# A change to a kernel

A Trainium2 kernel in raw Bass. Each change is traced through the code before it is run; then its result is given, and at the end why.

## The inputs

The reference program's inputs, by name, type and shape:

~~~text
x: float32 [8, 128, 128]
ctx_768: float32 [8, 77, 96]
L0_xattn_q_w: float32 [128, 128]
L0_xattn_q_b: float32 [128]
L0_xattn_kv_w: float32 [96, 256]
L0_xattn_kv_b: float32 [256]
L0_xattn_proj_w: float32 [128, 128]
L0_xattn_proj_b: float32 [128]
L0_ffn_norm_scale: float32 [128]
L0_ffn_wg: float32 [128, 16]
L0_ffn_bg: float32 [16]
L0_ffn_w1: float32 [16, 128, 256]
L0_ffn_b1: float32 [16, 256]
L0_ffn_w2: float32 [16, 128, 128]
L0_ffn_b2: float32 [16, 128]
L1_xattn_Wq: float32 [128, 1024]
L1_xattn_Wk: float32 [96, 1024]
L1_xattn_Wv: float32 [96, 1024]
L1_xattn_Wo: float32 [1024, 128]
L1_xattn_bo: float32 [128]
L1_ffn_Wr: float32 [128, 8]
L1_ffn_br: float32 [8]
L1_ffn_W1: float32 [8, 128, 512]
L1_ffn_b1: float32 [8, 512]
L1_ffn_W2: float32 [8, 512, 128]
L1_ffn_b2: float32 [8, 128]
~~~

## The kernel

This version passes the check below. Parts that the changes do not touch are left out, as marked.

~~~python
from contextlib import ExitStack
import numpy as np
import concourse.bass as bass
from concourse import mybir
ALU = mybir.AluOpType
ACT = mybir.ActivationFunctionType
F32 = mybir.dt.float32
I32 = mybir.dt.int32
U32 = mybir.dt.uint32
AX_X = mybir.AxisListType.X
B = 8
T = 128
D = 128
M = 77
DC = 96
NH = 16
HD = (8, 64)
VW = 32
NG = 4
GH = NH // NG
GM = GH * M
E = (16, 8)
TOPK = (4, 1)
REGION = 8
UNIT = (2, 1)
CAND = tuple(REGION // u for u in UNIT)
UNITS = tuple(B * TOPK[n] // UNIT[n] + E[n] for n in range(2))
EXTRA = UNITS[0] - E[0] - 1
LEAD = 8
ORDER = [("fixed", e) for e in range(LEAD)]
for _n in range(E[0] - LEAD):
    ORDER += [("extra", _n), ("fixed", LEAD + _n)]
ORDER += [("extra", _n) for _n in range(E[0] - LEAD, EXTRA)]
EXTRA_1 = B * T // 128 - 1
ORDER_1 = [("fixed", e) for e in range(E[1])] + [("extra", n) for n in range(EXTRA_1)]
NT = (EXTRA, EXTRA_1)
RES = ((0, 4), (4, 8), (8, 10), (10, 13), (13, 16))
FF = (128, 512)
WCOL = (2 * 128 + 128 + 2, 512 + 512 + 4 + 128)
EPS = 1e-5
WARM = (9, 8)
SLOT_WARM = 2
RAW = B - 2
BOTH = ((0, 7), (1, 0), (1, 6))
LOOP_WARM = (6, 6)
LIMIT = 7.0
ALPHA = 1.702
GATE_LIMIT = float(np.float32(LIMIT / (1.0 + np.exp(-ALPHA * LIMIT))))
RING = 4
NOWHERE = float(B * T)
LAG_H, LAG_HS, LAG_Y = (2, 1), 3, (4, 2)
META = 8
ROW = D + META
C_ID = 0
C_QB = C_ID + 128
C_KB = C_QB + 1
C_HEAD = C_KB + 2
C_NH = C_HEAD + 4
C_FIRST = C_NH + 1
C_LT = C_FIRST
C_ONE = C_LT + 128
C_IOTA = C_ONE + 128
C_RB = C_IOTA + 48
C_PL = C_RB + 16
C_PL_W = 3 + 16
C_RS = C_PL + 2 * C_PL_W
C_SUM = C_RS + 16
C_STD = C_SUM + 128
C_TOK = C_STD + 2
C_PAD = C_TOK + B
C_ALL = C_PAD + len(ORDER_1)
def shape_constants(q_b, kv_b):
    c = np.zeros((128, C_ALL), np.float32)
    c[:, C_QB] = q_b
    c[:, C_KB:C_KB + 2] = kv_b.reshape(2, 128).T
    p = np.arange(128)
    c[:, C_ID:C_ID + 128] = np.eye(128)
    c[:, C_LT:C_LT + 128] = p[:, None] < p[None, :]
    c[:, C_ONE:C_ONE + 128] = 1
    c[:, C_IOTA:C_IOTA + 48] = np.arange(48)
    c[:, C_HEAD:C_HEAD + 4] = (p[:, None] % 32) // 8 == np.arange(4)[None, :]
    c[0, C_RB:C_RB + 16] = np.arange(16) * REGION * 128
    for layer in range(2):
        o = C_PL + layer * C_PL_W
        e, t = p // CAND[layer], p % CAND[layer]
        c[:, o] = np.where(t == 0, 1e9, 128 * UNIT[layer] * t + REGION * 128 * e)
        c[:, o + 1] = REGION * e + UNIT[layer] * t - REGION * E[layer]
        c[:, o + 2] = e
        c[:, o + 3:o + 3 + E[layer]] = 128 * UNIT[layer] * (e[:, None] < np.arange(E[layer])[None, :])
    c[:, C_RS:C_RS + 16] = 256 * (np.arange(16) - 15)
    c[:, C_NH] = -0.5
    c[:, C_STD:C_STD + 2] = 0.5, -0.5
    c[:, C_PAD:C_PAD + len(ORDER_1)] = 128 * np.arange(len(ORDER_1)) + p[:, None]
    c[:, C_TOK:C_TOK + B] = 128 * np.arange(B) + p[:, None] - NOWHERE
    for j in range(GH):
        c[:, C_SUM + 40 * j:C_SUM + 40 * j + 8] = 1
    return c
def head_rows():
    c = np.zeros((128, GH, M), np.float32)
    for p in range(128):
        if p % 32 < GH:
            c[p, p % 32] = 1
    return c
FIRST = ((0, 1), (1, 4), (4, 8))
K0_BANK = ("T0", "T1", "T0")
XT0_BANK = ("S2", "M", "M")
Q0_BANK = ("S3", "O", "M")
KEYS_T = ("S2", "S3", "T0", "T1")
BANK = ({"xnT": "M", "u": "O", "logits": "M", "proj": "M", "rank": "M"},
        {"xnT": "O", "pv": "OM", "logits": "O", "proj": "M", "rank": "O"})
LAST = {("xnT", 0, 0): "T0", ("xnT", 1, 0): "T0", ("rank", 4, 0): "S0", ("xnT", 5, 0): "S1", ("logits", 5, 0): "S0", ("pv", 7, 1): "S2", ("proj", 7, 0): "S3",
        ("rank", 5, 0): "S0", ("xnT", 6, 0): "S1", ("logits", 6, 0): "M", ("xnT", 7, 0): "T0", ("rank", 6, 0): "S1",
        ("logits", 7, 0): "T1", ("rank", 7, 0): "S0"}
def bank_of(what, layer, b, n=0):
    if layer and (what, b, n) in LAST:
        return LAST[what, b, n]
    return BANK[layer]["pv"][n] if what == "pv" else BANK[layer][what]
def values_in(b):
    return (2 * b + 4, 2 * b + 5) if 0 < b < 4 else ()
def extras_at(p):
    return [m for m in range(EXTRA) if RING + (3 * m + 1) // 2 == p]
def plan_banks():
    job, count, next_key = {}, {}, [0]
    def use(bank, *what):
        count[bank] = count.get(bank, 0) + 1
        job[(bank, *what)] = count[bank]
    for n in range(3):
        use(K0_BANK[n], "k0", n)
    use("O", "v0", 0)
    use("M", "v0", 1)
    use("S2", "xT0", 0)
    use("S3", "q0", 0)
    use("M", "xT0", 1)
    use("M", "vbias")
    use("O", "q0", 1)
    use("M", "xT0", 2)
    def scores(layer, b):
        for g in range(NG):
            use(f"S{g}", "scores", layer, b, g)
    def maps(half, part=range(8)):
        for c in part:
            for k in range(2):
                use(map_bank(half, c, k), "map", half, c, k)
    def values(start, count):
        for n in range(start, start + count):
            use(v1_bank(n), "v1", n)
    def product(what, layer, b, n=0):
        use(bank_of(what, layer, b, n), what, layer, b, n)
    def transposed(layer, b, g):
        use(f"T{g % 2}", "pT", layer, b, g)
    def key_products(count):
        for n in range(next_key[0], next_key[0] + count):
            use(key_bank(n), "k1", n)
        next_key[0] += count
    def attention_0():
        for i in range(B):
            use("S0", "scores", 0, i, 0)
            use("S2", "scores", 0, i, 1)
            if i == 2:
                use("M", "q0", 2)
            if 0 <= i - 3 < B - 4:
                product("rank", 0, i - 3)
            if 0 <= i - 1:
                product("u", 0, i - 1)
            if 0 <= i - 2:
                product("xnT", 0, i - 2)
            use("S0", "nmT", i)
            if 0 <= i - 2:
                product("logits", 0, i - 2)
            for g in range(NG):
                use(KEYS_T[g], "keysT", i, g)
            if i >= B - 2:
                product("rank", 0, i - 2)
            if 0 <= i - 1:
                product("proj", 0, i - 1)
        key_products(2)
        product("xnT", 0, B - 2)
        use("T1", "sums", B - 1)
        product("u", 0, B - 1)
        product("logits", 0, B - 2)
        product("rank", 0, B - 2)
        product("proj", 0, B - 1)
        key_products(1)
        product("xnT", 0, B - 1)
        key_products(1)
        product("logits", 0, B - 1)
        key_products(2)
        product("rank", 0, B - 1)
# ... lines 189 to 238 left out
    def fill_in(n):
        key_products(1)
        values(n, 1)
# ... lines 242 to 255 left out
    def base(layer):
        for n in range(2):
            use(f"T{n}", "gT", layer, n)
        for n in range(2):
            use(f"T{n}", "b2", layer, n)
# ... lines 261 to 267 left out
    def units_1():
        for p in range(len(ORDER_1)):
            use(f"T{p % 2}", "x1", p)
            use(hbank(p, 0), "h1", p, 0)
            use(hbank(p, 1), "h1", p, 1)
            use(ybank(p), "y1", p)
# ... lines 274 to 280 left out
def hbank(p, half):
    return f"S{2 * (p % 2) + half}"
def ybank(p):
    return ("O", "M")[p % 2]
def v1_bank(n):
    if n >= 12:
        return ("T0", "T1", "S0", "S1")[n - 12]
    return ("T1", "O")[n % 2] if n >= 6 else ("O", "M")[n % 2]
def map_bank(half, c, k):
    if half and c >= 6:
        return (("O", "M"), ("T0", "T1"))[c - 6][k]
    return (("S0", "S1"), ("S2", "S3"), ("T0", "T1"))[(8 * half + c) % 3][k]
def key_bank(n):
    return ("S0", "S1", "S2", "S3", "T0", "T1")[n % 6]
def build(nc, x, ctxT, cst, ind, q_w, kv_w, proj_w, proj_b, norm_s, wg, bg, wp0, b2_0,
# ... lines 296 to 298 left out
    xs_dram = nc.dram_tensor("dispatched", [rows, ROW], F32, kind="Internal").ap()
    ys_dram = nc.dram_tensor("expert_out", [len(ORDER) * UNIT[0] * 128, D], F32, kind="Internal").ap()
    out_rows = out.rearrange("b t d -> (b t) d")
    with ExitStack() as ctx:
        def sb(name, shape, dt=F32):
            return ctx.enter_context(nc.sbuf_tensor(name, shape, dt))
        def sem(name):
            return ctx.enter_context(nc.semaphore(name))
        bank_S = ctx.enter_context(nc.psum_tensor("bank_S", [128, NG, 512], F32))
        bank = {f"S{g}": bank_S[:, g, :] for g in range(NG)}
        bank |= {n: ctx.enter_context(nc.psum_tensor(f"bank_{n}", [128, 512], F32)) for n in ("T0", "T1", "O", "M")}
        filled = {n: sem(f"filled_{n}") for n in bank}
        freed = {n: sem(f"freed_{n}") for n in bank}
        C = sb("C", [128, C_ALL])
        ident = C[:, C_ID:C_ID + 128]
        before = C[:, C_LT:C_LT + 128]
        ones = C[:, C_ONE:C_ONE + 128]
        X = sb("X", [128, B, D])
        XB = sb("XB", [128, B, D])
        XR = sb("XR", [128, B, D])
        rows_in = sb("rows_in", [128, B, ROW])
        XN = rows_in[:, :, 0:D]
        row_data = rows_in[:, :, D:ROW]
        X2 = sb("X2", [128, B, D])
        XA = sb("XA", [128, B, D])
        ctx_sb = sb("ctx_sb", [DC, B * M])
        qw_sb = sb("qw_sb", [128, 128])
        qb_sb = C[:, C_QB:C_QB + 1]
        kvb_sb = C[:, C_KB:C_KB + 2]
        kbm = sb("kbm", [128, GH])
        vb_bc = sb("vb_bc", [128, 128])
        pbv = sb("pbv", [128, 128])
        pw_sb = sb("pw_sb", [128, 128])
        pb_sb = sb("pb_sb", [128, 128])
        ns_sb = sb("ns_sb", [128, 128])
        wg_sb = sb("wg_sb", [128, 16])
        bg_sb = sb("bg_sb", [128, 16])
        b20_sb = sb("b20_sb", [16, 128])
        Wq_sb = sb("Wq_sb", [128, 8, 128])
        Wk_sb = sb("Wk_sb", [DC, 1024])
        Wv_sb = sb("Wv_sb", [DC, 1024])
        Wo_sb = sb("Wo_sb", [128, 8, 128])
        bo_sb = sb("bo_sb", [128, 128])
        Wr_sb = sb("Wr_sb", [128, 8])
        br_sb = sb("br_sb", [128, 8])
        wr_l, br_l = (wg_sb, Wr_sb), (bg_sb, br_sb)
        K1 = sb("K1", [128, 8, B * M])
        late = sb("late", [128, B * NH * HD[1]])
        V1 = late[0:M, :].rearrange("p (b h d) -> p b h d", b=B, h=NH)
        wd = late[:, 0:EXTRA * WCOL[0]].rearrange("p (u c) -> p u c", c=WCOL[0])
        wd1 = late[:, 0:EXTRA_1 * WCOL[1]].rearrange("p (u c) -> p u c", c=WCOL[1])
        W = sb("W", [128, B * NH * M])
        A1 = W[:].rearrange("p (b h m) -> p b h m", b=B, h=NH)
        o_q = GH * B * M
        o_i = o_q + B * T
        o_kv = o_i + GM
        o_v = E[1] * WCOL[1] - B * NH * VW
        KX0 = W[:, 0:o_q].rearrange("p (j m) -> p j m", j=GH)
        QT0 = W[:, o_q:o_i]
        ind_sb = W[:, o_i:o_kv]
        kvw_sb = W[0:DC, o_kv:o_kv + 256]
        V0 = W[0:M, o_v:o_v + B * NH * VW].rearrange("p (b h d) -> p b h d", b=B, h=NH)
        w0 = W[:, 0:E[0] * WCOL[0]].rearrange("p (u c) -> p u c", c=WCOL[0])
        w1 = W[:, 0:E[1] * WCOL[1]].rearrange("p (u c) -> p u c", c=WCOL[1])
        XT1 = sb("XT1", [128, 128])
        loop_in = sb("loop_in", [128, max(8 * ROW + 1024, len(ORDER_1) * ROW)])
        XT0 = loop_in[:, 0:B * T]
        scratch = sb("scratch", [128, 2 * NG * GM])
        P = scratch[:].rearrange("p (s g c) -> p s g c", s=2, g=NG)
        PT = sb("PT", [M, NG, GH * 128])
        negmax = sb("negmax", [128, NG, GH])
        PT0 = (PT[:], scratch[0:M, 0:NG * GH * 128].rearrange("p (g c) -> p g c", g=NG))
        NM = sb("NM", [128, 2, NG, 32])
        NMT = sb("NMT", [128, 128])
        recip = sb("recip", [128, NG, GH])
        psum = sb("psum", [128, 2, NG, GH])
        RS = sb("RS", [128, 128])
        OS = sb("OS", [128, 2, NH * 64])
        OT = sb("OT", [128, 8, 128])
        XNT = sb("XNT", [128, 128])
        zeros = sb("zeros", [128, ROW])
        warm = sb("warm", [128, 512], mybir.dt.bfloat16)
        st6 = sb("st6", [128, B, 6])
        mv = sb("mv", [128, B, 2])
        var_eps = sb("var_eps", [128, B, 2])
        rstd = sb("rstd", [128, B, 2])
        res_a = sb("res_a", [128, B])
        res_b = sb("res_b", [128, B])
        lg = sb("lg", [128, B, 16])
        top8 = sb("top8", [128, B, 8])
        idx8 = sb("idx8", [128, 8], U32)
        which = sb("which", [128, B, 4])
        rank_in = sb("rank_in", [128, B, 4])
        row_base = sb("row_base", [128, B, 4])
        vdif = sb("vdif", [128, B, 8])
        vexp = sb("vexp", [128, B, 8])
        vsum = sb("vsum", [128, B])
        vrec = sb("vrec", [128, B])
        gates = sb("gates", [128, B, 4])
        hot = sb("hot", [128, B, 4, 16])
        mask = sb("mask", [128, B, 16])
        mcum = sb("mcum", [128, B, 16])
        prod = sb("prod", [128, 2, 4, 16])
        slot_u = sb("slot_u", [128, B, 4], U32)
        gfp = sb("gfp", [128, B, 4, 16])
        gf = sb("gf", [128, B, 16])
        mexp = sb("mexp", [128, 64])
        act_c = sb("act_c", [128, 1])
        act_bc = sb("act_bc", [128, 128])
        pos_c = sb("pos_c", [128, 1])
        ohj = sb("ohj", [128, 48])
        table = sb("table", [1, 96], I32)
        pad_row = sb("pad_row", [128, len(ORDER_1)])
        token = sb("token", [128, len(ORDER_1)], U32)
        region_shift = sb("region_shift", [128, 16])
        red = sb("red", [128, B, 4])
        yslot = sb("yslot", [128, B, 4], U32)
        gfT = OT[0:16, :, :].rearrange("p c t -> p (c t)")
        G = sb("G", [128, 2, 4, 128])
        xin = loop_in[:, 0:8 * ROW].rearrange("p (u d) -> p u d", d=ROW)
        xeT = loop_in[:, 8 * ROW:8 * ROW + 1024].rearrange("p (u t) -> p u t", t=128)
        xin_1 = loop_in[:, 0:len(ORDER_1) * ROW].rearrange("p (u d) -> p u d", d=ROW)
        row_in = xin_1[:, :, D:ROW]
        xeT_1 = OT[:, 0:RING, :]
        ha, hb = (scratch[:, 512 * n:512 * n + 512].rearrange("p (u t) -> p u t", u=4) for n in range(2))
        hs = OS[:, 0, :].rearrange("p (u t) -> p u t", u=8)
        h1 = (ha, hb)
        y_sum = scratch[:, 1024:1280].rearrange("p (n d) -> p n d", n=2)
        rows_out = hs
        yo = OS[:, 1, :].rearrange("p (u t) -> p u t", u=8)
        act_in = sb("act_in", [128, 1])
        ld_x = [sem(f"ld_x{n}") for n in range(len(FIRST))]
        ld_cst = sem("ld_cst")
        ld_rest = sem("ld_rest")
        ld_a = sem("ld_a")
        ld_b = sem("ld_b")
        ld_k = sem("ld_k")
        ld_c = sem("ld_c")
        dve_step = sem("dve_step")
        pool_step = sem("pool_step")
        ones_v = sem("ones_v")
        zero_set = sem("zero_set")
        warm_ready = sem("warm_ready")
        zeroed = [sem(f"zeroed{n}") for n in range(REGION + 1)]
        xb_ready = sem("xb_ready")
        ln_stats = sem("ln_stats")
        ln_rstd = sem("ln_rstd")
        xa_ready = sem("xa_ready")
        max_ready = sem("max_ready")
        p_ready = sem("p_ready")
        nm_zeroed = sem("nm_zeroed")
        kbm_ready = sem("kbm_ready")
        vb_ready = sem("vb_ready")
        xnp_ready = sem("xnp_ready")
        res_ready = sem("res_ready")
        residual = sem("residual")
        rt_stats = sem("rt_stats")
        rt_rstd = sem("rt_rstd")
        xn_ready = sem("xn_ready")
        vdif_ready = sem("vdif_ready")
        vexp_ready = sem("vexp_ready")
        mask_ready = sem("mask_ready")
        cum_ready = sem("cum_ready")
        raw_ready = sem("raw_ready")
        slot_ready = sem("slot_ready")
        scattered = [sem(f"scattered{n}") for n in range(2)]
        gf_ready = sem("gf_ready")
        mexp_ready = sem("mexp_ready")
        act_ready = sem("act_ready")
        ohj_ready = sem("ohj_ready")
        yslot_ready = sem("yslot_ready")
        base_ready = sem("base_ready")
        gathered = [sem(f"gathered{n}") for n in range(2)]
        gathered_first = [sem(f"gathered_first{k}") for k in range(TOPK[0])]
        combined = sem("combined")
        x_in = [[sem(f"x_in{n}_{q}") for q in range((RING, len(ORDER_1))[n])] for n in range(2)]
        w_in = [[sem(f"w_in{n}_{q}") for q in range(NT[n])] for n in range(2)]
        w_res = [sem(f"w_res{g}") for g in range(len(RES))]
        w_res1 = [sem(f"w_res1_{e}") for e in range(E[1])]
        token_set = sem("token_set")
        words_zeroed = sem("words_zeroed")
        dif_ready = sem("dif_ready")
        exp_ready = sem("exp_ready")
        gate_set = sem("gate_set")
        xr_ready = sem("xr_ready")
        row_ready = sem("row_ready")
        row_out = [sem(f"row_out{q}") for q in range(8)]
        bias_res = sem("bias_res")
        bias_dyn = sem("bias_dyn")
        gate_ready = sem("gate_ready")
        gate_cut = sem("gate_cut")
        hb_ready = sem("hb_ready")
        hs_ready = sem("hs_ready")
        y_out = [sem(f"y_out{q}") for q in range(RING)]
        def J(b, *what):
            return job[(b, *what)]
        def product(what, layer, b, n=0):
            bk = bank_of(what, layer, b, n)
            return bk, J(bk, what, layer, b, n)
        def chosen(layer, b):
            return hot[:, b, 0, 0:E[1]] if layer else mask[:, b, :]
        def count_before(b, e):
            return mcum[:, b - 1, 0:e] if b else C[:, C_RB:C_RB + e]
        def tbank(q):
            return f"T{q % 2}"
        def weights_of(p):
            kind, n = ORDER[p]
            return w0[:, n, :] if kind == "fixed" else wd[:, n, :]
        def weights_1(p):
            kind, n = ORDER_1[p]
            return w1[:, n, :] if kind == "fixed" else wd1[:, n, :]
        def res_group(e):
            return [g for g, (lo, hi) in enumerate(RES) if lo <= e < hi][0]
        block = ctx.enter_context(nc.Block())
        @block.sync
        def _(sp):
            xv = x.rearrange("b t d -> t b d")
            sp.dma_start(X[:, 0:1, :], xv[:, 0:1, :]).then_inc(ld_x[0], 16)
            sp.dma_start(qw_sb[:], q_w).then_inc(ld_a, 16)
            for n in (1, 2):
                lo, hi = FIRST[n]
                sp.dma_start(X[:, lo:hi, :], xv[:, lo:hi, :]).then_inc(ld_x[n], 16)
            sp.dma_start(pb_sb[:], proj_b.partition_broadcast(128)).then_inc(ld_b, 16)
            sp.dma_start(pw_sb[:], proj_w).then_inc(ld_b, 16)
            sp.dma_start(ns_sb[:], norm_s.partition_broadcast(128)).then_inc(ld_b, 16)
            sp.dma_start(wg_sb[:], wg).then_inc(ld_b, 16)
            sp.dma_start(bg_sb[:], bg.partition_broadcast(128)).then_inc(ld_b, 16)
            sp.dma_start(b20_sb[:], b2_0).then_inc(ld_b, 16)
            sp.wait_ge(zero_set, 1)
            xz = xs_dram[0:REGION * E[0] * 128, :].rearrange("(e r p) d -> r p e d", r=REGION, p=128)
            for r in range(REGION):
                sp.dma_start(xz[r], zeros[:, None, :].to_broadcast([128, E[0], ROW])).then_inc(zeroed[r], 16)
            sp.dma_start(xs_dram[REGION * E[0] * 128:rows, :].rearrange("(u p) d -> p u d", p=128),
                         zeros[:, None, :].to_broadcast([128, 2, ROW])).then_inc(zeroed[REGION], 16)
            sp.dma_start(Wk_sb[:], Wk).then_inc(ld_k, 16)
            sp.dma_start(Wv_sb[:], Wv).then_inc(ld_c, 16)
            sp.dma_start(Wq_sb[:], Wq).then_inc(ld_c, 16)
            sp.dma_start(Wo_sb[:], Wo).then_inc(ld_c, 16)
            sp.dma_start(bo_sb[:], bo.partition_broadcast(128)).then_inc(ld_c, 16)
            sp.dma_start(Wr_sb[:], Wr).then_inc(ld_c, 16)
            sp.dma_start(br_sb[:], br.partition_broadcast(128)).then_inc(ld_c, 16)
            for bk in KEYS_T:
                sp.wait_ge(filled[bk], J(bk, "keysT", B - 1, KEYS_T.index(bk)))
            for g, (lo, hi) in enumerate(RES):
                if hi * WCOL[0] > o_v:
                    sp.wait_ge(filled["O"], J("O", "u", 0, B - 1, 0))
                sp.dma_start(w0[:, lo:hi, :], wp0[lo:hi, :, :].rearrange("e p n -> p e n")).then_inc(w_res[g], 16)
            def load_extra(n):
                ex = sp.value_load(table[0:1, EXTRA + n:EXTRA + n + 1], min_val=0, max_val=E[0] - 1)
                sp.dma_start(wd[:, n, :], wp0[bass.ds(ex, 1), :, :].rearrange("e p n -> p (e n)"))\
                    .then_inc(w_in[0][n], 16)
            sp.wait_ge(scattered[0], 16 * B * TOPK[0])
            for p, (kind, n) in enumerate(ORDER):
                if p == RING:
                    sp.wait_ge(freed["O"], J("O", "table", 0))
                    sp.wait_ge(zeroed[REGION], 16)
                for m in extras_at(p):
                    load_extra(m)
                if p >= RING:
                    sp.wait_ge(filled[tbank(p)], J(tbank(p), "x0", p - RING))
                if kind == "fixed":
                    row = n * REGION * 128
                else:
                    row = sp.snap(sp.value_load(table[0:1, n:n + 1], min_val=0, max_val=REGION * E[0]) * 128)
                r = 2 * (p % RING)
                sp.dma_start(xin[:, r:r + 2, :], xs_dram[bass.ds(row, 256), :].rearrange("(p u) d -> p u d", u=2))\
                    .then_inc(x_in[0][p % RING], 16)
            for u in (len(ORDER) - 2, len(ORDER) - 1):
                sp.wait_ge(filled[ybank(u)], J(ybank(u), "y0", u))
            for e in range(E[1]):
                sp.wait_ge(filled["S3"], J("S3", "scores", 1, e, 3))
                sp.dma_start(w1[:, e, :], wp1[e]).then_inc(w_res1[e], 16)
            sp.wait_ge(scattered[1], 16 * B * TOPK[1])
            for e in range(E[1]):
                row = REGION * 128 * e
                sp.dma_start(xin_1[:, e, :], xs_dram[row:row + 128, :]).then_inc(x_in[1][e], 16)
            sp.wait_ge(freed["O"], J("O", "table", 1))
            def load_extra_1(n):
                ex = sp.value_load(table[0:1, EXTRA_1 + n:EXTRA_1 + n + 1], min_val=0, max_val=E[1] - 1)
                sp.dma_start(wd1[:, n, :], wp1[bass.ds(ex, 1), :, :].rearrange("e p n -> p (e n)"))\
                    .then_inc(w_in[1][n], 16)
            for n in range(EXTRA_1):
                load_extra_1(n)
                row = sp.snap(sp.value_load(table[0:1, n:n + 1], min_val=0, max_val=REGION * E[1]) * 128)
                sp.dma_start(xin_1[:, E[1] + n, :], xs_dram[bass.ds(row, 128), :]).then_inc(x_in[1][E[1] + n], 16)
            for q in range(8):
                sp.wait_ge(row_out[q], 16 * len(range(q, len(ORDER_1), 8)))
            for q in range(RING):
                sp.wait_ge(y_out[q], 16 * len(range(q, len(ORDER), RING)))
        @block.gpsimd
        def _(pool):
            steps = [0]
            def link(ins):
                steps[0] += 1
                ins.then_inc(pool_step, 1)
                pool.wait_ge(pool_step, steps[0])
            nc.gpsimd.memset(zeros[:], 0.0).then_inc(zero_set, 1)
            nc.gpsimd.memset(V0[:, 0:5], 0.0).then_inc(ones_v, 1)
            def rsqrt_eps(dst, tmp, src, n):
                link(nc.gpsimd.tensor_scalar(tmp, src, EPS, None, ALU.add))
                return nc.gpsimd.tensor_tensor(dst, tmp, C[:, C_NH:C_NH + 1].to_broadcast([128, n]) if n > 1 else C[:, C_NH:C_NH + 1], ALU.pow)
            pool.wait_ge(ld_cst, 16)
            for n, (lo, hi) in enumerate(FIRST):
                pool.wait_ge(ln_stats, n + 1)
                rsqrt_eps(rstd[:, lo:hi, 0], var_eps[:, lo:hi, 0], mv[:, lo:hi, 1], hi - lo).then_inc(ln_rstd, 1)
            pool.wait_ge(freed["M"], J("M", "vbias"))
            for b in range(B):
                nc.gpsimd.tensor_tensor(XB[:, b, :], X[:, b, :], pbv[:], ALU.add).then_inc(xb_ready, 1)
            pool.wait_ge(ld_rest, 16)
            nc.gpsimd.memset(row_data, 0.0).then_inc(words_zeroed, 1)
            def route_rstd(layer, b):
                pool.wait_ge(rt_stats, layer * B + b + 1)
                if layer == 0:
                    nc.gpsimd.tensor_scalar(var_eps[:, b, 0:1], mv[:, b, 1:2], EPS, None, ALU.add)
                    link(nc.gpsimd.tensor_scalar(var_eps[:, b, 1:2], mv[:, b, 1:2], 1.0 + EPS, EPS * EPS,
                                                 ALU.mult, ALU.add))
                    nc.gpsimd.tensor_tensor(rstd[:, b, :], var_eps[:, b, :],
                                            C[:, C_NH:C_NH + 1].to_broadcast([128, 2]), ALU.pow).then_inc(rt_rstd, 1)
                else:
                    link(nc.gpsimd.tensor_scalar(var_eps[:, b, 0:1], row_data[:, b, 1:2], EPS, None, ALU.add))
                    nc.gpsimd.tensor_tensor(row_data[:, b, 2:4], var_eps[:, b, 0:1].to_broadcast([128, 2]),
                                            C[:, C_STD:C_STD + 2], ALU.pow).then_inc(rt_rstd, 1)
            def scatter(layer, b, which=None):
                pool.wait_ge(slot_ready, layer * B + b + 1)
                pool.wait_ge(xn_ready, layer * B + b + 1)
                if layer == 0:
                    pool.wait_ge(zeroed[b], 16)
                    if b == 0:
                        pool.wait_ge(words_zeroed, 1)
                else:
                    pool.wait_ge(gate_set, b + 1)
                for k in which or range(TOPK[layer]):
                    nc.gpsimd.indirect_dma_start(
                        out=xs_dram, out_offset=bass.IndirectOffsetOnAxis(ap=slot_u[:, b, k:k + 1], axis=0),
                        in_=rows_in[:, b, :], in_offset=None).then_inc(scattered[layer], 16)
            def gather(b, which=None):
                if b >= 2:
                    pool.wait_ge(combined, b - 1)
                for k in which or range(TOPK[0]):
                    nc.gpsimd.indirect_dma_start(
                        out=G[:, b % 2, k, :], out_offset=None, in_=ys_dram,
                        in_offset=bass.IndirectOffsetOnAxis(ap=yslot[:, b, k:k + 1], axis=0))\
                        .then_inc(gathered[b % 2] if b else gathered_first[k], 16)
            def ln_pow(b):
                pool.wait_ge(ln_stats, len(FIRST) + b + 1)
                rsqrt_eps(rstd[:, b, 0:1], var_eps[:, b, 0:1], mv[:, b, 1:2], 1).then_inc(ln_rstd, 1)
            for b in range(B - 3):
                route_rstd(0, b)
                if b:
                    scatter(0, b - 1)
            scatter(0, B - 4, range(2))
            route_rstd(0, B - 3)
            scatter(0, B - 4, range(2, 4))
            scatter(0, B - 3, range(2))
            route_rstd(0, B - 2)
            scatter(0, B - 3, range(2, 4))
            scatter(0, B - 2, range(1))
            route_rstd(0, B - 1)
            scatter(0, B - 2, range(1, 4))
            scatter(0, B - 1)
            def fixed_units():
                for g, (lo, hi) in enumerate(RES):
                    pool.wait_ge(w_res[g], 16)
                    nc.gpsimd.tensor_tensor(w0[:, lo:hi, 385], w0[:, lo:hi, 385], ones[:, 0:hi - lo], ALU.add)\
                        .then_inc(bias_res, 1)
                for p in range(len(ORDER) + 2):
                    if 0 <= p - 2 < len(ORDER) and ORDER[p - 2][0] == "extra":
                        n = ORDER[p - 2][1]
                        pool.wait_ge(w_in[0][n], 16)
                        bias = wd[:, n, 385:386]
                        nc.gpsimd.tensor_tensor(bias, bias, ones[:, 0:1], ALU.add).then_inc(bias_dyn, 1)
            fixed_units()
            pool.wait_ge(scattered[0], 16 * B * TOPK[0])
            nc.gpsimd.drain()
            nc.gpsimd.tensor_copy(row_data[:, :, 5], C[:, C_TOK:C_TOK + B]).then_inc(token_set, 1)
            pool.wait_ge(yslot_ready, 1)
            for q in range(RING):
                pool.wait_ge(y_out[q], 16 * len(range(q, len(ORDER), RING)))
            gather(0)
            gather(1, (0, 1))
            ln_pow(0)
            gather(1, (2, 3))
            gather(2, (0, 1, 2))
            ln_pow(1)
            gather(2, (3,))
            for b in range(B):
                if b + 3 < B:
                    gather(b + 3, (0, 1))
                if b + 2 < B:
                    ln_pow(b + 2)
                if b + 3 < B:
                    gather(b + 3, (2, 3))
                if 0 <= b - 1:
                    route_rstd(1, b - 1)
                if 0 <= b - 3:
                    scatter(1, b - 3)
            route_rstd(1, B - 1)
            scatter(1, B - 3)
            scatter(1, B - 2)
            scatter(1, B - 1)
            nc.gpsimd.drain()
            for u in range(len(ORDER_1)):
                pool.wait_ge(row_ready, u + 1)
                nc.gpsimd.indirect_dma_start(
                    out=out_rows, out_offset=bass.IndirectOffsetOnAxis(ap=token[:, u:u + 1], axis=0),
                    in_=rows_out[:, u % 8, :], in_offset=None, bounds_check=B * T - 1, oob_is_err=False)\
                    .then_inc(row_out[u % 8], 16)
        @block.scalar
        def _(act):
            act.dma_start(C[:, 0:C_FIRST], cst[:, 0:C_FIRST]).then_inc(ld_cst, 16)
            act.dma_start(ctx_sb[:], ctxT).then_inc(ld_a, 16)
            act.dma_start(kvw_sb[:], kv_w).then_inc(ld_a, 16)
            act.dma_start(ind_sb[:], ind).then_inc(ld_b, 16)
            act.dma_start(C[:, C_FIRST:C_ALL], cst[:, C_FIRST:C_ALL]).then_inc(ld_rest, 16)
            act.wait_ge(zero_set, 1)
            nc.scalar.activation(act_in[:], zeros[:, 0:1], ACT.Exp)
            def copy_out(bk, n, dst, src, func=ACT.Copy, **kw):
                act.wait_ge(filled[bk], n)
                nc.scalar.activation(dst, src, func, **kw).then_inc(freed[bk], 1)
            act.wait_ge(ld_cst, 16)
            def keys_out(n):
                bk, (lo, hi) = K0_BANK[n], FIRST[n]
                act.wait_ge(filled[bk], J(bk, "k0", n))
                act.wait_ge(kbm_ready, 1)
                for j in range(GH):
                    ins = nc.scalar.activation(KX0[:, j, M * lo:M * hi], bank[bk][:, 0:M * (hi - lo)],
                                               ACT.Identity, bias=kbm[:, j:j + 1],
                                               scale=C[:, C_HEAD + j:C_HEAD + j + 1])
                ins.then_inc(freed[bk], 1)
            def values_out(n):
                bk = ("O", "M")[n]
                act.wait_ge(ones_v, 2)
                act.wait_ge(filled[bk], J(bk, "v0", n))
                v = bank[bk][0:M, :].rearrange("p (b g j d) -> p b g j d", b=4, g=NG, j=GH)
                vx = V0[:, 4 * n:4 * n + 4, :, :].rearrange("p b (g j) c -> p b g j c", j=GH)
                for j in range(GH):
                    ins = nc.scalar.activation(vx[:, :, :, j, 8 * j:8 * j + 8], v[:, :, :, j, :], ACT.Copy)
                ins.then_inc(freed[bk], 1)
            def exps_0(b, g):
                if b >= 2:
                    act.wait_ge(filled["O"], J("O", "u", 0, b - 2, 0))
                copy_out(KEYS_T[g], J(KEYS_T[g], "keysT", b, g), PT0[b % 2][:, g, :], bank[KEYS_T[g]][0:M, :],
                         ACT.Exp, scale=float(HD[0]) ** -0.5)
            def nm_out(b):
                if b > 0:
                    act.wait_ge(filled["T1"], J("T1", "keysT", b - 1, NG - 1))
                act.wait_ge(filled["S0"], J("S0", "nmT", b))
                nc.scalar.activation(NMT[:], bank["S0"][:, 384:512], ACT.Copy).then_inc(freed["S0"], 1)
            def xn_scaled(b):
                act.wait_ge(xnp_ready, b + 1)
                act.wait_ge(rt_rstd, b + 1)
                nc.scalar.activation(XN[:, b, :], XA[:, b, :], ACT.Copy, scale=rstd[:, b, 1:2]).then_inc(xn_ready, 1)
            def exps(b, g, heads=range(GH)):
                act.wait_ge(max_ready, 2 * b + g // 2 + 1)
                tb = f"T{g % 2}"
                if b >= 2:
                    act.wait_ge(filled[tb], J(tb, "pT", 1, b - 2, g))
                else:
                    act.wait_ge(filled["O"], J("O", "u", 0, B - 1, 0))
                for j in heads:
                    ins = nc.scalar.activation(P[:, b % 2, g, M * j:M * j + M], bank[f"S{g}"][:, M * j:M * j + M], ACT.Exp,
                                               bias=negmax[:, g, j:j + 1], accum_out=psum[:, b % 2, g, j:j + 1])
                if heads[-1] == GH - 1:
                    ins.then_inc(freed[f"S{g}"], 1)
            def pT_out(layer, b, g):
                if layer and b > 0:
                    bk, n = product("pv", 1, b - 1, g // 2)
                    act.wait_ge(filled[bk], n)
                else:
                    act.wait_ge(filled["O"], J("O", "u", 0, B - 1, 0))
                bk = f"T{g % 2}"
                copy_out(bk, J(bk, "pT", layer, b, g), PT[:, g, :], bank[bk][0:M, :])
            def xT_out(b):
                if b > 0:
                    act.wait_ge(filled["S3"], J("S3", "scores", 1, b - 1, 3))
                copy_out("T0", J("T0", "xT", b), XT1[:], bank["T0"][:, 0:128])
            def map_out(half, part):
                for c in part:
                    for k in range(1 + ((half, c) in BOTH)):
                        bk = map_bank(half, c, k)
                        copy_out(bk, J(bk, "map", half, c, k), A1[:, 4 * half:4 * half + 4, 2 * c + k, :],
                                 bank[bk][:, 0:308].rearrange("p (b m) -> p b m", b=4))
            def v1_out(n):
                bk, b, half = v1_bank(n), n // 2, n % 2
                copy_out(bk, J(bk, "v1", n), V1[:, b, 8 * half:8 * half + 8, :],
                         bank[bk][0:M, :].rearrange("p (h d) -> p h d", h=8))
            def oT_out(layer, b, n):
                bk, use = product("pv", layer, b, n)
                if b > 0 or layer:
                    pk, done = product("proj", layer, b - 1) if b else product("proj", 0, B - 1)
                    act.wait_ge(filled[pk], done)
                copy_out(bk, use, OT[:, 4 * n:4 * n + 4, :], bank[bk][:].rearrange("p (c t) -> p c t", c=4))
            def xnT_out(layer, b):
                bk, use = product("xnT", layer, b)
                if b > 0 or layer:
                    lk, done = product("logits", layer, b - 1) if b else product("logits", 0, B - 1)
                    act.wait_ge(filled[lk], done)
                copy_out(bk, use, XNT[:], bank[bk][:, 0:128])
            def gate_exps():
                act.wait_ge(vdif_ready, 1)
                nc.scalar.activation(vexp[:, :, 0:4], vdif[:, :, 0:4], ACT.Exp).then_inc(vexp_ready, 1)
            def gate_exp(b):
                act.wait_ge(dif_ready, b + 1)
                nc.scalar.activation(vexp[:, b, :], vdif[:, b, :], ACT.Exp).then_inc(exp_ready, 1)
            def k1_out(start, count):
                for n in range(start, start + count):
                    bk, c, half = key_bank(n), n // 2, n % 2
                    copy_out(bk, J(bk, "k1", n), K1[:, c, 308 * half:308 * half + 308], bank[bk][:, 0:308],
                             scale=float(HD[1]) ** -0.5)
            def attention_0():
                for i in range(B):
                    if i == 2:
                        copy_out("M", J("M", "q0", 2), QT0[:, 512:1024], bank["M"][:], ACT.Identity, bias=qb_sb)
                    if 0 <= i - 2:
                        xnT_out(0, i - 2)
                    nm_out(i)
                    if 0 <= i - 2:
                        xn_scaled(i - 2)
# ... lines 817 to 887 left out
            def gT_out(n):
                bk = f"T{n}"
                copy_out(bk, J(bk, "gT", 0, n), gfT[0:E[0], 512 * n:512 * n + 512], bank[bk][0:E[0], :])
# ... lines 891 to 904 left out
            def fixed_units():
                for p in range(len(ORDER) + LAG_Y[0]):
                    if p < len(ORDER):
                        if p >= RING:
                            for half in range(2):
                                hbk = hbank(p - RING, half)
                                act.wait_ge(filled[hbk], J(hbk, "h0", p - RING, half))
                        r = 2 * (p % RING)
                        copy_out(tbank(p), J(tbank(p), "x0", p), xeT[:, r:r + 2, :],
                                 bank[tbank(p)][:, 0:256].rearrange("p (u t) -> p u t", u=2))
                    if 0 <= p - LAG_H[0] < len(ORDER):
                        u = p - LAG_H[0]
                        hbk, s2 = hbank(u, 0), slice(2 * (u % 2), 2 * (u % 2) + 2)
                        if u >= 2:
                            act.wait_ge(hs_ready, u - 1)
                        act.wait_ge(filled[hbk], J(hbk, "h0", u, 0))
                        nc.scalar.activation(ha[:, s2, :], bank[hbk][:, 0:256].rearrange("p (u t) -> p u t", u=2),
                                             ACT.Gelu_apprx_sigmoid, bias=weights_of(u)[:, 384:385])\
                            .then_inc(freed[hbk], 1)
                    if 0 <= p - LAG_Y[0]:
                        u = p - LAG_Y[0]
                        if u >= RING:
                            act.wait_ge(y_out[u % RING], 16 * (u // RING))
                        r = 2 * (u % RING)
                        copy_out(ybank(u), J(ybank(u), "y0", u), yo[:, r:r + 2, :],
                                 bank[ybank(u)][:, 0:256].rearrange("p (u t) -> p u t", u=2))
                        kind, n = ORDER[u]
                        row = 256 * (n if kind == "fixed" else E[0] + n)
                        act.wait_ge(freed[ybank(u)], J(ybank(u), "y0", u))
                        act.dma_start(ys_dram[row:row + 256, :].rearrange("(p u) d -> p u d", u=2),
                                      yo[:, r:r + 2, :]).then_inc(y_out[u % RING], 16)
                        if p - len(ORDER) in (0, 1):
                            gT_out(p - len(ORDER))
                    if 6 <= p < 6 + B:
                        b = p - 6
                        if b == 0:
                            act.wait_ge(res_ready, 1)
                        nc.scalar.activation(XR[:, b, :], XR[:, b, :], ACT.Identity, bias=res_b[:, b:b + 1],
                                             scale=res_a[:, b:b + 1]).then_inc(residual, 1)
# ... lines 944 to 972 left out
        def _(dve):
            steps = [0]
            def link(ins):
                steps[0] += 1
                ins.then_inc(dve_step, 1)
                dve.wait_ge(dve_step, steps[0])
            def stats(src, b, dst=mv):
                link(nc.vector.bn_stats(st6[:, b, :], src))
                return nc.vector.bn_aggr(dst[:, b, 0:2], st6[:, b, :])
# ... lines 982 to 990 left out
            def xT0_out(n):
                bk, (lo, hi) = XT0_BANK[n], FIRST[n]
                dve.wait_ge(filled[bk], J(bk, "xT0", n))
                nc.vector.tensor_copy(XT0[:, T * lo:T * hi], bank[bk][:, 0:T * (hi - lo)]).then_inc(freed[bk], 1)
            def q0_out(n):
                bk, (lo, hi) = Q0_BANK[n], FIRST[n]
                dve.wait_ge(filled[bk], J(bk, "q0", n))
                nc.vector.tensor_scalar(QT0[:, T * lo:T * hi], bank[bk][:, 0:T * (hi - lo)], qb_sb, None, ALU.add)\
                    .then_inc(freed[bk], 1)
            def first_norm(b):
                nc.vector.tensor_scalar(XA[:, b, :], X[:, b, :], mv[:, b, 0:1], rstd[:, b, 0:1],
                                        ALU.subtract, ALU.mult).then_inc(xa_ready, 1)
# ... lines 1003 to 1012 left out
            def bias_out():
                dve.wait_ge(ld_b, LD_B)
                n = J("M", "vbias")
                dve.wait_ge(filled["M"], n)
                nc.vector.tensor_tensor(pbv[:], bank["M"][:, 0:128], pb_sb[:], ALU.add).then_inc(freed["M"], 1)
# ... lines 1018 to 1041 left out
            def map_out(half, part):
                for c in part:
                    bk = map_bank(half, c, 1)
                    dve.wait_ge(filled[bk], J(bk, "map", half, c, 1))
                    nc.vector.tensor_copy(A1[:, 4 * half:4 * half + 4, 2 * c + 1, :],
                                          bank[bk][:, 0:308].rearrange("p (b m) -> p b m", b=4)).then_inc(freed[bk], 1)
            def v1_out(n):
                bk, b, half = v1_bank(n), n // 2, n % 2
                dve.wait_ge(filled[bk], J(bk, "v1", n))
                nc.vector.tensor_copy(V1[:, b, 8 * half:8 * half + 8, :],
                                      bank[bk][0:M, :].rearrange("p (h d) -> p h d", h=8)).then_inc(freed[bk], 1)
            def last_sums():
                dve.wait_ge(filled["T1"], J("T1", "sums", B - 1))
                nc.vector.reciprocal(RS[:], bank["T1"][:, 0:128]).then_inc(freed["T1"], 1)
# ... lines 1056 to 1075 left out
            def normed(layer, b):
                dve.wait_ge(rt_rstd, layer * B + b + 1)
                nc.vector.tensor_scalar(XN[:, b, :], XR[:, b, :], row_data[:, b, 0:1], row_data[:, b, 3:4],
                                        ALU.subtract, ALU.mult).then_inc(xn_ready, 1)
            def raw_rows(b):
                dve.wait_ge(rt_stats, B + b + 1)
                nc.vector.tensor_scalar(XA[:, b, :], XR[:, b, :], row_data[:, b, 0:1], None, ALU.subtract)\
                    .then_inc(raw_ready, 1)
            def centred(b):
                dve.wait_ge(rt_stats, b + 1)
                nc.vector.scalar_tensor_tensor(XA[:, b, :], XR[:, b, :], mv[:, b, 0:1], ns_sb[:],
                                               ALU.subtract, ALU.mult).then_inc(xnp_ready, 1)
            def logits_out(layer, b):
                e = E[layer]
                bk, n = product("logits", layer, b)
                dve.wait_ge(filled[bk], n)
                if layer and b < RAW:
                    ins = nc.vector.tensor_tensor(lg[:, b, 0:e], bank[bk][:, 0:e], br_l[layer][:, 0:e], ALU.add)
                else:
# ... lines 1095 to 1099 left out
            def choose(layer, b):
                top_indices(layer, b)
                top_mask(layer, b)
            def top_indices(layer, b):
                e, k = E[layer], TOPK[layer]
                bk, n = product("logits", layer, b)
                if layer:
# ... lines 1107 to 1110 left out
            def top_mask(layer, b):
                e, k = E[layer], TOPK[layer]
                ins = nc.vector.tensor_tensor(hot[:, b, 0:k, 0:e],
                                              C[:, None, C_IOTA:C_IOTA + e].to_broadcast([128, k, e]),
# ... lines 1115 to 1130 left out
            def place(layer, b):
                e, k = E[layer], TOPK[layer]
                bk, n = product("rank", layer, b)
                dve.wait_ge(filled[bk], n)
# ... lines 1135 to 1145 left out
            def combine(b, part=None):
                k = TOPK[0]
                if b:
                    dve.wait_ge(gathered[b % 2], 16 * k * (b // 2 + b % 2))
                for j in part or range(k):
# ... lines 1151 to 1154 left out
                    if j < k - 1:
                        link(ins)
                if part and k - 1 not in part:
                    return
                ins.then_inc(combined, 1)
# ... lines 1160 to 1163 left out
            def attn_norm(b):
                dve.wait_ge(ln_rstd, len(FIRST) + b + 1)
                nc.vector.tensor_scalar(XA[:, b, :], X2[:, b, :], mv[:, b, 0:1], rstd[:, b, 0:1],
                                        ALU.subtract, ALU.mult).then_inc(xa_ready, 1)
# ... lines 1168 to 1304 left out
            def result_slots():
                rs = C_RS
                e, bk = E[0], B * TOPK[0]
                dve.wait_ge(filled["M"], J("M", "start", 0))
                nc.vector.tensor_tensor(region_shift[:, 0:e], bank["M"][:, 0:e], C[:, rs:rs + e], ALU.subtract)\
# ... lines 1310 to 1336 left out
            def fixed_units():
                for p in range(LAG_H[0], len(ORDER) + LAG_HS):
                    if 0 <= p - LAG_HS:
                        u = p - LAG_HS
                        s2, r = slice(2 * (u % 2), 2 * (u % 2) + 2), 2 * (u % RING)
                        dve.wait_ge(freed[hbank(u, 0)], J(hbank(u, 0), "h0", u, 0))
                        nc.vector.tensor_scalar(ha[:, s2, :], ha[:, s2, :], GATE_LIMIT, None, ALU.min)\
                            .then_inc(gate_cut, 1)
                        dve.wait_ge(gate_cut, u + 1)
                        nc.vector.scalar_tensor_tensor(hs[:, r:r + 2, :], hb[:, s2, :], 1.0 - LIMIT, ha[:, s2, :],
                                                       ALU.max, ALU.mult).then_inc(hs_ready, 1)
                    if p - LAG_H[0] < len(ORDER):
                        u = p - LAG_H[0]
                        kind, n = ORDER[u]
                        s2, hbk = slice(2 * (u % 2), 2 * (u % 2) + 2), hbank(u, 1)
                        if kind == "fixed":
                            dve.wait_ge(bias_res, res_group(n) + 1)
                        else:
                            dve.wait_ge(bias_dyn, n + 1)
                        if u >= 2:
                            dve.wait_ge(hs_ready, u - 1)
                        dve.wait_ge(filled[hbk], J(hbk, "h0", u, 1))
                        nc.vector.tensor_scalar(hb[:, s2, :], bank[hbk][:, 0:256].rearrange("p (u t) -> p u t", u=2),
                                                weights_of(u)[:, 385:386], LIMIT + 1.0, ALU.add, ALU.min)\
                            .then_inc(freed[hbk], 1)
# ... lines 1362 to 1413 left out
        def _(pe):
            def use(bk, n):
                if n > 1:
                    pe.wait_ge(freed[bk], n - 1)
                return bank[bk]
            def keep_clock(o, n=1):
                for _ in range(n):
                    nc.tensor.matmul(o[:], warm[:, 0:128], warm[:], start=True, stop=True)
            pe.wait_ge(warm_ready, 1)
            keep_clock(bank["T0"], WARM[0])
            def k0(n):
                bk, (lo, hi) = K0_BANK[n], FIRST[n]
                o = use(bk, J(bk, "k0", n))
                nc.tensor.matmul(o[:, 0:M * (hi - lo)], kvw_sb[:, 0:128], ctx_sb[:, M * lo:M * hi],
                                 start=True, stop=True).then_inc(filled[bk], 1)
# ... lines 1429 to 1452 left out
            def vbias():
                o = use("M", J("M", "vbias"))
                pe.wait_ge(ld_b, LD_B)
                pe.wait_ge(vb_ready, 1)
                nc.tensor.matmul(o[:, 0:128], vb_bc[:], pw_sb[:], start=True, stop=True).then_inc(filled["M"], 1)
# ... lines 1458 to 1471 left out
            def shiftT(b):
                o = use("S0", J("S0", "nmT", b))
                pe.wait_ge(freed["S2"], J("S2", "scores", 0, b, 1))
                nc.tensor.transpose(o[:, 384:512], NM[:, b % 2, :, :], ident).then_inc(filled["S0"], 1)
# ... lines 1476 to 1537 left out
            def scores(b, n):
                if n == 0:
                    pe.wait_ge(freed["T0"], J("T0", "xT", b))
                if b % 4 == 0 and n == 0:
                    for c in (4, 5, 6, 7):
                        for k in range(2):
# ... lines 1544 to 1583 left out
            def xnT(layer, b):
# ... lines 1585 to 1590 left out
                else:
                    pe.wait_ge(xn_ready, B + b + 1)
                rows = XN if layer and b < RAW else XA
                nc.tensor.transpose(o[:, 0:128], rows[:, b, :], ident).then_inc(filled[bk], 1)
            def logits(layer, b):
# ... lines 1596 to 1611 left out
            def xT(b):
                o = use("T0", J("T0", "xT", b))
                pe.wait_ge(xa_ready, B + b + 1)
                nc.tensor.transpose(o[:, 0:128], XA[:, b, :], ident).then_inc(filled["T0"], 1)
# ... lines 1616 to 1798 left out
            def fixed_units():
                for p in range(len(ORDER) + LAG_Y[0]):
                    if p < len(ORDER):
                        o = use(tbank(p), J(tbank(p), "x0", p))
                        if p == 0:
                            keep_clock(o, LOOP_WARM[0])
                        pe.wait_ge(x_in[0][p % RING], 16 * (p // RING + 1))
                        for u in range(2):
                            ins = nc.tensor.transpose(o[:, 128 * u:128 * u + 128], xin[:, 2 * (p % RING) + u, 0:D], ident)
                        ins.then_inc(filled[tbank(p)], 1)
                    if 0 <= p - LAG_H[0] < len(ORDER):
                        u = p - LAG_H[0]
                        kind, n = ORDER[u]
                        pe.wait_ge(freed[tbank(u)], J(tbank(u), "x0", u))
                        if kind == "fixed":
                            pe.wait_ge(w_res[res_group(n)], 16)
                        else:
                            pe.wait_ge(w_in[0][n], 16)
                        r = 2 * (u % RING)
                        for half in range(2):
                            hbk = hbank(u, half)
                            o = use(hbk, J(hbk, "h0", u, half))
                            nc.tensor.matmul(o[:, 0:256], weights_of(u)[:, 128 * half:128 * half + 128], xeT[:, r:r + 2, :],
                                             start=True, stop=True).then_inc(filled[hbk], 1)
                    if 0 <= p - LAG_Y[0]:
                        u = p - LAG_Y[0]
                        o = use(ybank(u), J(ybank(u), "y0", u))
                        if p >= len(ORDER):
                            base_part(p - len(ORDER))
                        pe.wait_ge(hs_ready, u + 1)
                        for m in range(2):
                            ins = nc.tensor.matmul(o[:, 128 * m:128 * m + 128], hs[:, 2 * (u % RING) + m, :],
                                                   weights_of(u)[:, 256:384], start=True, stop=True)
                        ins.then_inc(filled[ybank(u)], 1)
# ... lines 1833 to 1870 left out
LD_A = 16 * 3
LD_B = 16 * 7
LD_C = 16 * 6
def kernel(x, ctx_768, L0_xattn_q_w, L0_xattn_q_b, L0_xattn_kv_w, L0_xattn_kv_b, L0_xattn_proj_w, L0_xattn_proj_b,
# ... lines 1875 to 1879 left out
    def a(v):
        return np.asarray(v)
# ... lines 1882 to 1911 left out
    aps = {k: nc.dram_tensor(f"{k}_dram", v.shape, mybir.dt.from_np(v.dtype), kind="ExternalInput").ap()
           for k, v in arrays.items()}
    out = nc.dram_tensor("out_dram", (B, T, D), F32, kind="ExternalOutput").ap()
# ... lines 1915 to 1918 left out
~~~

## The check

Each version is built for the chip and then run in the instruction-level simulator with its race detector on. The run must end, and the outputs must be finite and agree with the reference within bounds. A version can fail by a data race, a semaphore race, a deadlock, NaN or inf, wrong values, a read of memory that it has not written, or a refusal by the build. The simulator fills memory that was never written with NaN and refuses most reads of bytes that still belong to an earlier tile.

## Change 1, to the kernel above

~~~diff
--- before.py
+++ after.py
@@ -461,7 +461,8 @@
         cum_ready = sem("cum_ready")
         raw_ready = sem("raw_ready")
         slot_ready = sem("slot_ready")
-        scattered = [sem(f"scattered{n}") for n in range(2)]
+        scattered_0 = [sem(f"scattered_0{n}") for n in range(2)]
+        scattered_1 = sem("scattered_1")
         gf_ready = sem("gf_ready")
         mexp_ready = sem("mexp_ready")
         act_ready = sem("act_ready")
@@ -547,7 +548,8 @@
                 ex = sp.value_load(table[0:1, EXTRA + n:EXTRA + n + 1], min_val=0, max_val=E[0] - 1)
                 sp.dma_start(wd[:, n, :], wp0[bass.ds(ex, 1), :, :].rearrange("e p n -> p (e n)"))\
                     .then_inc(w_in[0][n], 16)
-            sp.wait_ge(scattered[0], 16 * B * TOPK[0])
+            for n in range(2):
+                sp.wait_ge(scattered_0[n], 16 * B * TOPK[0] // 2)
             for p, (kind, n) in enumerate(ORDER):
                 if p == RING:
                     sp.wait_ge(freed["O"], J("O", "table", 0))
@@ -568,7 +570,7 @@
             for e in range(E[1]):
                 sp.wait_ge(filled["S3"], J("S3", "scores", 1, e, 3))
                 sp.dma_start(w1[:, e, :], wp1[e]).then_inc(w_res1[e], 16)
-            sp.wait_ge(scattered[1], 16 * B * TOPK[1])
+            sp.wait_ge(scattered_1, 16 * B * TOPK[1])
             for e in range(E[1]):
                 row = REGION * 128 * e
                 sp.dma_start(xin_1[:, e, :], xs_dram[row:row + 128, :]).then_inc(x_in[1][e], 16)
@@ -628,9 +630,12 @@
                 else:
                     pool.wait_ge(gate_set, b + 1)
                 for k in which or range(TOPK[layer]):
+                    landed = scattered_1 if layer else scattered_0[k % 2]
+                    if layer == 0 and b < B - 3 and b + k // 2:
+                        pool.wait_ge(landed, 16 * (2 * b + k // 2))
                     nc.gpsimd.indirect_dma_start(
                         out=xs_dram, out_offset=bass.IndirectOffsetOnAxis(ap=slot_u[:, b, k:k + 1], axis=0),
-                        in_=rows_in[:, b, :], in_offset=None).then_inc(scattered[layer], 16)
+                        in_=rows_in[:, b, :], in_offset=None).then_inc(landed, 16)
             def gather(b, which=None):
                 if b >= 2:
                     pool.wait_ge(combined, b - 1)
@@ -668,7 +673,8 @@
                         bias = wd[:, n, 385:386]
                         nc.gpsimd.tensor_tensor(bias, bias, ones[:, 0:1], ALU.add).then_inc(bias_dyn, 1)
             fixed_units()
-            pool.wait_ge(scattered[0], 16 * B * TOPK[0])
+            for n in range(2):
+                pool.wait_ge(scattered_0[n], 16 * B * TOPK[0] // 2)
             nc.gpsimd.drain()
             nc.gpsimd.tensor_copy(row_data[:, :, 5], C[:, C_TOK:C_TOK + B]).then_inc(token_set, 1)
             pool.wait_ge(yslot_ready, 1)
~~~

### Trace

1. Hunks in order.
 - Hunk 1: `scattered` (two semaphores, one per layer) becomes `scattered_0` (two semaphores, layer 0) and `scattered_1` (one, layer 1).
 - Hunk 2: SP's wait before the layer-0 `xin` loads becomes two waits, each `16 * B * TOPK[0] // 2`.
 - Hunk 3: SP's layer-1 wait names `scattered_1`, with the value `16 * B * TOPK[1]`.
 - Hunk 4: `scatter` picks `landed` by layer and by `k % 2`, adds a pool wait for some layer-0 scatters, and increments `landed`. Touched data stay `rows_in[:, b, :]`, `slot_u` and `xs_dram`.
 - Hunk 5: the pool's wait before rewriting `row_data[:, :, 5]` becomes two waits.
 - No tile, bank or shape changes.

2. Hunk 1: do the semaphores still fit? The Trainium skill (NeuronCore Architecture page) gives 256 per core.
 - `filled` and `freed` are 16, `ld_x` 3, the other loads 6, the two step counters 2, then 3, `zeroed` 9: 39.
 - `xb_ready` to `vb_ready` and `xnp_ready` are 10, `res_ready` to `slot_ready` 11: 60.
 - `scattered_0` and `scattered_1` are 3, `gf_ready` to `base_ready` 6, `gathered` 2, `gathered_first` 4, `combined` 1: 76.
 - `x_in` is 4 + 15, since `ORDER_1` has 8 + 7 entries; `w_in` is 15 + 7; `w_res` 5; `w_res1` 8: 130.
 - The seven from `token_set` to `row_ready`, `row_out` 8, six more, `y_out` 4: 155.
 That is 155, one more than before, of the 256 on the core, of which some are reserved. The generated names are `scattered_00`, `scattered_01` and `scattered_1`, all distinct.

3. Hunk 2: does 256 on each semaphore mean every scatter has landed? `16 * B * TOPK[0] // 2` evaluates left to right: 16·8 = 128, ·4 = 512, //2 = 256. Each b issues k = 0, 2 on `scattered_0[0]` and k = 1, 3 on `scattered_0[1]`. That is two per b, 16 per semaphore over eight b, each adding 16: 256. The split calls must still cover each k once:
 - b = 0 to 3 use the full range inside the loop, `for b in range(B - 3)` with `scatter(0, b - 1)`.
 - b = 4 is `range(2)` then `range(2, 4)`; b = 5 likewise.
 - b = 6 is `range(1)` then `range(1, 4)`; b = 7 is the full range.
 All 32 are issued, so 256 is the total on each semaphore and no proper subset of increments can reach it. The DMA page of the Trainium skill warns that two DMAs in flight on one semaphore can meet a partial count between them. A wait for the whole total is outside that case. SP therefore reads `xs_dram` only after all 32 writes.

4. Hunk 3: layer 1 has `TOPK[1]` = 1, so k = 0 only, and `landed` is `scattered_1`. Eight scatters add 16·8 = 128, and SP waits for 128. The layer-1 scatters run once each: `scatter(1, b - 3)` for b = 3 to 7 gives 0 to 4, then 5, 6 and 7. The total is met exactly, with no layer-0 increment on that name.

5. Hunk 4, the new wait: `if layer == 0 and b < B - 3 and b + k // 2: pool.wait_ge(landed, 16 * (2 * b + k // 2))`. Could a wait be met by a mixture of increments, or ask for more than has been issued?
 - b = 0, k = 0 and k = 1: the term `b + k // 2` is 0, so no wait, and each is the first on its semaphore.
 - b = 0, k = 2: waits `scattered_0[0]` ≥ 16; only k = 0 has been issued there. k = 3 waits `scattered_0[1]` ≥ 16; only k = 1 there.
 - b = 1, k = 0: waits 32; k = 0 and 2 of b = 0 give 32. k = 3 waits `scattered_0[1]` ≥ 48; b = 0 gives two and k = 1 of b = 1 the third.
 - b = 4, first call, k = 0 and 1: wait 128; b = 0 to 3 gave 8·16 = 128 on each.
 - b = 4, second call, k = 2: waits 144; 8 + 1 earlier scatters on `scattered_0[0]` give 144. k = 3 is the same on `scattered_0[1]`.
 - b = 5, 6, 7: `b < 5` is false, so no wait; up to seven scatters per semaphore may be in flight, counting the last one of b = 4.
 Every intermediate value is exactly the sum of all increments issued so far on that semaphore, and the next increment is issued by the same pool program after the wait. No later DMA can fill in for an earlier one. Beyond b = 4 the only remaining waits are for the total of 256.

6. Could the added waits stop the pool for ever? They stand after `slot_ready`, `xn_ready`, `zeroed[b]` and `words_zeroed` and wait only on scatters the pool has already issued. A DMA in flight waits on no semaphore; the same skill page says that any wait is taken on the issuing sequencer. Its data, `rows_in` and `slot_u`, were ready at issue. While the pool stalls, `route_rstd` for the next b comes later, so `rt_rstd` comes later and ACT's `xn_scaled` waits longer; no step in that chain is needed for the earlier scatter's completion. SP's zero fills need only `zero_set`, raised by the first pool memset. The chain therefore has no cycle through the new waits.

7. Could a slower pool expose a memory race? Scatter (0, b) reads `rows_in[:, b, :]`, distinct per b. The later writer of those rows on the pool is `tensor_copy(row_data[:, :, 5], ...)`, which stands after both 256 waits. Writers on other engines, such as `normed`, act in layer 1. `normed` waits `rt_rstd` past `B`, and those increments come from `route_rstd(1, ...)`, which the pool issues after the same two waits and `fixed_units`. The statistics that write the layer-1 `row_data` words, and the code writing `slot_u` in `place`, are left out, so their own waits stay unjudged. `token_set` still follows all 32 scatters, exactly as before the diff.

8. Hunk 5: the pool waits 256 on each semaphore before `drain` and the copy. Both orders of arrival are covered because the waits are sequential. SP and the pool only read these counts, and nothing clears them. The old name `scattered` is replaced in every printed line that used it: SP twice, the increment, the pool wait. An unseen use in left-out lines is not judged.

9. Neighbours: `landed` is assigned inside the k loop before both its uses, so each DMA gets its own semaphore. The pool's `link` counter is untouched, since waits do not change `steps`. The out-of-place writes to `xs_dram` keep the same rows and the same `zeroed[b]` ordering, with strictly more order between scatters than the old version had.

10. Weighing: the riskiest new piece is the intermediate count on a shared semaphore, closed by `16 * (2 * b + k // 2)`, which equals everything issued so far. The totals of 256 and 128 match the issued scatters, and no cycle or loss of order follows. The forecast is that the version passes, with small doubt left for lines not printed.

Verdict before the run: it passes the check (chance of passing: 92 in 100).

### Result

The version passed the check.

## Why change 1 passed

A near version failed with a semaphore race:

~~~text
SemaphoreRace: Pool (I-885) waits for semaphore $160 scattered0 >= 16, which can be met by Pool (I-879) (incremented it to 16) and also by Pool (I-882) (incremented it to 32): on hardware the wait may pass after either.
~~~

From that version to this one:

~~~diff
--- before.py
+++ after.py
@@ -41,5 +41,4 @@
 WARM = (9, 8)
 SLOT_WARM = 2
-PACE = 2
 RAW = B - 2
 BOTH = ((0, 7), (1, 0), (1, 6))
@@ -463,5 +462,6 @@
         raw_ready = sem("raw_ready")
         slot_ready = sem("slot_ready")
-        scattered = [sem(f"scattered{n}") for n in range(2)]
+        scattered_0 = [sem(f"scattered_0{n}") for n in range(2)]
+        scattered_1 = sem("scattered_1")
         gf_ready = sem("gf_ready")
         mexp_ready = sem("mexp_ready")
@@ -549,5 +549,6 @@
                 sp.dma_start(wd[:, n, :], wp0[bass.ds(ex, 1), :, :].rearrange("e p n -> p (e n)"))\
                     .then_inc(w_in[0][n], 16)
-            sp.wait_ge(scattered[0], 16 * B * TOPK[0])
+            for n in range(2):
+                sp.wait_ge(scattered_0[n], 16 * B * TOPK[0] // 2)
             for p, (kind, n) in enumerate(ORDER):
                 if p == RING:
@@ -570,5 +571,5 @@
                 sp.wait_ge(filled["S3"], J("S3", "scores", 1, e, 3))
                 sp.dma_start(w1[:, e, :], wp1[e]).then_inc(w_res1[e], 16)
-            sp.wait_ge(scattered[1], 16 * B * TOPK[1])
+            sp.wait_ge(scattered_1, 16 * B * TOPK[1])
             for e in range(E[1]):
                 row = REGION * 128 * e
@@ -630,10 +631,10 @@
                     pool.wait_ge(gate_set, b + 1)
                 for k in which or range(TOPK[layer]):
-                    landed = b * TOPK[0] + k + 1 - PACE
-                    if layer == 0 and b < B - 3 and landed > 0:
-                        pool.wait_ge(scattered[0], 16 * landed)
+                    landed = scattered_1 if layer else scattered_0[k % 2]
+                    if layer == 0 and b < B - 3 and b + k // 2:
+                        pool.wait_ge(landed, 16 * (2 * b + k // 2))
                     nc.gpsimd.indirect_dma_start(
                         out=xs_dram, out_offset=bass.IndirectOffsetOnAxis(ap=slot_u[:, b, k:k + 1], axis=0),
-                        in_=rows_in[:, b, :], in_offset=None).then_inc(scattered[layer], 16)
+                        in_=rows_in[:, b, :], in_offset=None).then_inc(landed, 16)
             def gather(b, which=None):
                 if b >= 2:
@@ -673,5 +674,6 @@
                         nc.gpsimd.tensor_tensor(bias, bias, ones[:, 0:1], ALU.add).then_inc(bias_dyn, 1)
             fixed_units()
-            pool.wait_ge(scattered[0], 16 * B * TOPK[0])
+            for n in range(2):
+                pool.wait_ge(scattered_0[n], 16 * B * TOPK[0] // 2)
             nc.gpsimd.drain()
             nc.gpsimd.tensor_copy(row_data[:, :, 5], C[:, C_TOK:C_TOK + B]).then_inc(token_set, 1)
~~~

The fragile place is `pool.wait_ge(landed, 16 * (2 * b + k // 2))`, a wait below the final total on a semaphore that several scatters raise. It holds because `landed` is `scattered_0[k % 2]`: when a waiting scatter is reached, exactly `2 * b + k // 2` scatters have been issued on that semaphore. For b = 0, k = 2 that is one (k = 0), so 16 needs it alone. For b = 4, k = 2 it is nine, so 144 needs all nine. From b = 5 on there is no such wait, and the two closing waits ask for 256, the whole of 16 increments.

The near version kept one semaphore and `PACE = 2`. At b = 0, k = 2 it computed 0 + 2 + 1 - 2 = 1 and waited for 16 while k = 0 and k = 1 were both in flight on `scattered[0]`. These are likely I-879 and I-882, with I-885 the scatter that waits; the message says that 16 "can be met by" either.

The rule comes from the message and from the Trainium skill's DMA page: two DMAs in flight must not share a semaphore with a wait below their sum, unless the increment left out is ordered after the wait or after those counted. On a chip (not run), that near wait only paced issue; all data consumers still waited for the total of 512.

The trace in hindsight. Step 5 decided it, by matching each intermediate value to the scatters already issued on that semaphore; its values 16, 32, 48, 128 and 144 recount correctly. Steps 2 to 4 also recount: 155 semaphores, 256 and 128. Step 7 has a false phrase: "The later writer of those rows on the pool is `tensor_copy(row_data[:, :, 5], ...)`". There are two kinds of later pool write: `route_rstd(1, ...)` also writes `row_data[:, b, 2:4]`, after the same two waits of 256, so its conclusion stands. Step 9 also has a false phrase, "so each DMA gets its own semaphore": 16 scatters share each semaphore of `scattered_0` and eight share `scattered_1`. The sharing is safe because of the full sums counted in steps 3 to 5. Steps 7 and 8 left open the unseen lines of `place`, the layer-1 statistics and any further use of the old name; the pass settles these for the simulator only.

To carry over. When a change adds pacing waits on a DMA semaphore shared by several transfers, list for each wait the increments already issued on that semaphore, and check that the awaited value equals their full sum, or that each increment left out is ordered after those counted. If more are in flight than the value counts, and one left out is not so ordered, a different transfer can meet the wait.
